# A change to a kernel

A Trainium2 kernel in raw Bass. Each change is traced through the code before it is run; then its result is given, and at the end why.

## The inputs

From the reference program:

~~~python
kernel_name = 'mk_gnn_resnorm_d2_gnn_r8_3ecc0a'
~~~

The reference program's inputs, by name, type and shape:

~~~text
x: float32 [6250, 128]
src: int32 [206250]
dst: int32 [206250]
edge_attr_128: float32 [206250, 128]
edge_attr_16: float32 [206250, 16]
edge_weight1: float32 [206250, 1]
L0_gnn_W_lin: float32 [128, 128]
L0_gnn_W_edge: float32 [128, 16]
L0_gnn_att_src: float32 [1, 4, 32]
L0_gnn_att_dst: float32 [1, 4, 32]
L0_gnn_att_edge: float32 [1, 4, 32]
L0_gnn_bias: float32 [128]
L0_gnn_ln_gamma: float32 [128]
L0_gnn_ln_beta: float32 [128]
L1_gnn_Wq: float32 [128, 128]
L1_gnn_Wk: float32 [128, 128]
L1_gnn_Wv: float32 [128, 128]
~~~

## The kernel

This version passes the check below. Parts that the changes do not touch are left out, as marked.

~~~python
import numpy as np
import concourse.bass as bass
from concourse import mybir
F32 = mybir.dt.float32
BF16 = mybir.dt.bfloat16
I32 = mybir.dt.int32
ALU = mybir.AluOpType
ACT = mybir.ActivationFunctionType
AX = mybir.AxisListType
P = 128
NODES, FEAT = 6250, 128
EDGES = 206250
HEADS0, HEADS1 = 4, 8
EDGE_DIM = 16
GROUP = 8
CHUNK_GROUPS = 12
CHUNK_TILES = GROUP * CHUNK_GROUPS
RUNS = P // HEADS0
RUN = CHUNK_TILES * P // RUNS
RUN_TILES = RUN // P
TILES = -(-EDGES // P)
CHUNKS = -(-TILES // CHUNK_TILES)
TILES0 = CHUNKS * CHUNK_TILES
GROUPS0 = TILES0 // GROUP
GROUPS1 = -(-TILES // GROUP)
LAST_TILES = TILES - (CHUNKS - 1) * CHUNK_TILES
LAST_GROUPS = -(-LAST_TILES // GROUP)
NODE_BLOCKS = -(-(NODES + P) // P)
NODE_ROWS = NODE_BLOCKS * P
MROW = FEAT + HEADS0
XROW = MROW + HEADS0
PARTS = 3
WIN = 42
KWIN = PARTS * WIN
PASS_MUL, PASS_SHIFT = 25, 10
MAX_PASSES = (NODES * PASS_MUL >> PASS_SHIFT) + 1
FIN = 4
FIN_NODES = FIN * P
# ... lines 39 to 44 stand in the diff
ROOT_MAGIC = 0x5F3759DF
SLOPE = 0.2
NEG = -1e30
assert LAST_MUL * FIN_LAST * P >= 1 << LAST_SHIFT
assert FIN_NODES == 1 << 9 and KWIN <= P and PASS_MUL * WIN >= 1 << PASS_SHIFT and GROUP * EDGE_DIM == P and CHUNKS % 2 == 1
assert RUN_TILES * RUNS == CHUNK_TILES and LAST_GROUPS % 2 == 0
def counter(eng, name):
    reg = eng.alloc_register(name)
    eng.reg_mov(reg, 0)
    return reg
def window_starts(eng, regs, base_row, first_group, pass_no):
    eng.reg_load(regs, base_row[0:1, bass.DynSlice(first_group, len(regs))])
    out = []
    for reg in regs:
        eng.reg_add(reg, reg, pass_no * WIN)
        eng.reg_alu(reg, reg, NODES, op=ALU.min)
        out.append(eng.snap(reg, min_val=0, max_val=NODES))
    return out
def rows_start(eng, reg, fin_row, slot, pass_no, nb):
    eng.reg_load(reg, fin_row[0:1, bass.DynSlice(slot, 1)])
    eng.reg_add(reg, reg, pass_no * (nb * P))
    eng.reg_alu(reg, reg, NODE_ROWS - nb * P, op=ALU.min)
    return eng.snap(reg, min_val=0, max_val=NODE_ROWS - nb * P)
# ... lines 68 to 74 stand in the diff
    def sb(name, shape, dt=F32):
        return nc.alloc_sbuf_tensor(name, shape, dt).ap()
    x_table = nc.dram_tensor("x_table", [NODE_ROWS, XROW], F32, kind="Internal").ap()
    ai_table = nc.dram_tensor("ai_table", [NODE_ROWS, PARTS, HEADS0], BF16, kind="Internal").ap()
    q_table = nc.dram_tensor("q_table", [NODE_ROWS, PARTS, FEAT], BF16, kind="Internal").ap()
# ... lines 80 to 82 left out
    iota_sb = sb("iota_sb", [P, WIN])
# ... lines 84 to 86 left out
    drel = sb("drel", [P, TILES0])
    base_sb = sb("base_sb", [1, GROUPS0], I32)
    passes_sb = sb("passes_sb", [P, 1], I32)
    fin_sb = sb("fin_sb", [1, CHUNKS], I32)
    rows_sb = sb("rows_sb", [P, 3 * FEAT])
    w_sb = sb("w_sb", [P, 3 * FEAT])
    sumT = sb("sumT", [P, NODE_ROWS])
# ... lines 94 to 99 stand in the diff
    node_pass = sb("node_pass", [P, 1])
    ring = sb("ring", [P, RING_COLS])
    work = sb("work", [P, 5 * GROUP * P])
    score = sb("score", [P, HEADS0, CHUNK_TILES])
    ahead = sb("ahead", [P, RUN])
    back = sb("back", [P, RUN])
    dst_pair = sb("dst_pair", [P, 2 * GROUP * P], I32)
    dst_all = [dst_pair[:, i * GROUP * P:(i + 1) * GROUP * P] for i in range(2)]
    idx_all = sb("idx_all", [P, 2 * CHUNK_TILES], I32)
    idx0 = [idx_all[:, i * CHUNK_TILES:(i + 1) * CHUNK_TILES] for i in range(2)]
# ... lines 110 to 113 left out
    dst_i = ring[:, 0:TILES0].bitcast(I32)
    base_i = ring[:, TILES0:TILES0 + GROUPS0].bitcast(I32)
    last_i = ring[:, TILES0 + GROUPS0:TILES0 + 2 * GROUPS0].bitcast(I32)
    span_i = ring[:, TILES0 + 2 * GROUPS0:TILES0 + 3 * GROUPS0].bitcast(I32)
    fin_i = ring[:, TILES0 + 3 * GROUPS0:TILES0 + 3 * GROUPS0 + CHUNKS + 1].bitcast(I32)
    fin_span = ring[:, TILES0 + 3 * GROUPS0 + 32:TILES0 + 3 * GROUPS0 + 32 + CHUNKS].bitcast(I32)
    fin_passes = ring[:, TILES0 + 3 * GROUPS0 + 60:TILES0 + 3 * GROUPS0 + 61].bitcast(I32)
    last_passes = ring[:, TILES0 + 3 * GROUPS0 + 61:TILES0 + 3 * GROUPS0 + 62].bitcast(I32)
    at = TILES0 + 3 * GROUPS0 + 64
# ... lines 123 to 140 left out
    ai_out = S("ai_out")
# ... lines 142 to 144 left out
    folded = S("folded")
    folded_sb = S("folded_sb")
    xT_in = [S(f"xT_in{i}") for i in range(3)]
    rows_made = S("rows_made")
    rows_copied = S("rows_copied")
# ... lines 150 to 155 stand in the diff
    PIECES = NODE_BLOCKS // (2 * PIECE_PAIRS)
    PIECE_NODES = 2 * PIECE_PAIRS * P
    LOADS = ((0, 1), (1, 3), (3, PIECES))
    assert PIECES * PIECE_NODES == NODE_ROWS and at + 4 * AI <= RING_COLS and at + 2 * AI >= CHUNK_TILES * XROW
    raw_rows = [work[:, t * FEAT:(t + 1) * FEAT] for t in range(2 * (GROUP * (WIN + MROW) + MROW) // FEAT)]
    raw_rows += [rest[:, t * FEAT:(t + 1) * FEAT] for rest in (ahead, back) for t in range(RUN_TILES)]
    assert RAW_TILES <= len(raw_rows) and RAW_TILES % RAW_BATCH == 0
    pair_ps = [psum[:, (2 + j) * 512:(2 + j) * 512 + 2 * W0] for j in range(PIECE_PAIRS)]
    def prepare_sync(sp):
        sp.dma_start(idx0[0], src_idx0[0, :, :]).then_inc(first_idx_in, 16)
        for to, of in ((w_lin_sb, w_lin), (att_sb, att), (rhs0[:, 0:FEAT], w_linT), (w_edge_sb, w_edge),
                       (att_edge_sb, att_edge), (own_tile_sb, own_tile)):
            sp.dma_start(to, of).then_inc(weights_in, 16)
        for i, (first, past) in enumerate(LOADS):
# ... lines 170 to 175 stand in the diff
            sp.dma_start(x_table[bass.DynSlice(i * PIECE_NODES, PIECE_NODES), :].rearrange("(b p) w -> p b w", p=P),
                         table_rows[:, bass.DynSlice(i * 2 * PIECE_PAIRS, 2 * PIECE_PAIRS), :]).then_inc(rows_out, 16)
        sp.wait_ge(ai_split, 1)
        sp.dma_start(ai_table.rearrange("(b p) s h -> p b (s h)", p=P), ai_parts.rearrange("p b s h -> p b (s h)"))\
          .then_inc(ai_out, 16)
    def prepare_gpsimd(pool):
        pool.wait_ge(first_idx_in, 16)
        for t in range(RAW_TILES):
            pool.indirect_dma_start(raw_rows[t], None, xpad, bass.IndirectOffsetOnAxis(idx0[0][:, t:t + 1], 0))\
                .then_inc(raw_in, 16)
        pool.wait_ge(rows_out, 16 * PIECES)
    def prepare_tensor(pe):
# ... lines 188 to 199 left out
        for load, (first, past) in enumerate(LOADS):
            pe.wait_ge(xT_in[load], 16)
            for i in range(first, past):
                piece(i)
    def prepare_scalar(act):
        for to, of in ((base_i, base_rep), (last_i, last_rep), (base_sb, base_row), (fin_sb, fin_row), (dst_i, dst_tile)):
            act.dma_start(to, of).then_inc(ints_in, 16)
        for to, of in ((ident_sb, ident), (iota_sb, iota), (sel_sb, sel), (sel_heads_sb, sel_heads), (fold_sb, fold), (node_col, node_of), (rows_sb, rows), (w_sb, wqkvT)):
# ... lines 208 to 216 left out
    def prepare_vector(dve):
# ... lines 218 to 223 left out
        dve.tensor_tensor(out=we_att.rearrange("p (t h) -> p t h", h=HEADS0),
                          in0=bank[1][:, 0:HEADS0].unsqueeze(1).to_broadcast([P, GROUP, HEADS0]),
                          in1=own_tile_sb.rearrange("p (t h) -> p t h", h=HEADS0), op=ALU.mult)
        with dve.Fori(0, PIECES) as i:
            for j in range(PIECE_PAIRS):
                dve.wait_ge(rows_copied, PIECE_PAIRS * (i + 1) + j + 1)
                dve.tensor_copy(ai_all[:, bass.DynSlice((i * PIECE_PAIRS + j) * 2 * HEADS0, 2 * HEADS0)]
# ... lines 231 to 235 left out
        for part in range(1, PARTS):
            dve.drain()
            dve.tensor_tensor(out=per_block(ai_rest if part == 1 else ai_all),
                              in0=per_block(ai_all if part == 1 else ai_rest),
                              in1=ai_parts[:, :, part - 1, :], op=ALU.subtract)
            dve.drain()
            last = dve.tensor_copy(ai_parts[:, :, part, :], per_block(ai_rest if part == 1 else ai_all))
# ... lines 243 to 246 left out
        dve.tensor_tensor(out=drel.rearrange("p (g t) -> p g t", t=GROUP),
                          in0=dst_i.rearrange("p (g t) -> p g t", t=GROUP),
                          in1=base_i.unsqueeze(2).to_broadcast([P, GROUPS0, GROUP]), op=ALU.subtract)
# ... lines 250 to 259 left out
        dve.memset(fin_i[:, CHUNKS:CHUNKS + 1], NODES + WIN)
        dve.tensor_copy(fin_i[:, 1:CHUNKS],
                        base_i.rearrange("p (s g) -> p s g", g=CHUNK_GROUPS)[:, 1:CHUNKS, 0])
# ... lines 263 to 271 left out
        dve.tensor_scalar(fin_passes, fin_passes, 9, None, ALU.arith_shift_right)
        dve.tensor_scalar(last_passes, last_passes, LAST_SHIFT, None, ALU.arith_shift_right)
        dve.drain()
        dve.tensor_tensor(out=fin_passes, in0=fin_passes, in1=last_passes, op=ALU.max)
        dve.drain()
# ... lines 277 to 283 stand in the diff
        rhs0=rhs0, raw_rows=raw_rows, raw_in=raw_in, prologue_over=prologue_over, ahead=ahead, back=back, score=score,
        we_att=we_att, ring=ring, idx0=idx0, idx_all=idx_all, idx0_in=idx0_in, idx1=idx1, work=work, dst_all=dst_all, dst_pair=dst_pair, psum=psum, bank=bank, wide=wide)
    first = layer0(nc, S, sb, shared)
    second = layer1(nc, S, sb, shared)
    with nc.Block() as block:
        @block.sync
        def _(eng):
            prepare_sync(eng)
            first[0](eng)
            second[0](eng)
        @block.gpsimd
        def _(eng):
            prepare_gpsimd(eng)
            first[1](eng)
            second[1](eng)
        @block.tensor
        def _(eng):
            prepare_tensor(eng)
            first[2](eng)
            second[2](eng)
        @block.scalar
        def _(eng):
            prepare_scalar(eng)
            first[3](eng)
            second[3](eng)
        @block.vector
        def _(eng):
            prepare_vector(eng)
            first[4](eng)
            second[4](eng)
def layer0(nc, S, sb, shared):
    k = shared
    GP = GROUP * P
    cut = [0]
    def part(cols):
        cut[0] += cols
        return k["work"][:, cut[0] - cols:cut[0]]
    onehot = [part(GROUP * WIN).rearrange("p (t n) -> p t n", t=GROUP) for _ in range(2)]
    message = [part(GROUP * MROW).rearrange("p (t f) -> p t f", t=GROUP) for _ in range(2)]
    sum_rows = [part(MROW)[0:WIN, :] for _ in range(2)]
    onehotT = [part(GP // 2).bitcast(BF16)[0:KWIN, :] for _ in range(2)]
    ROWS = CHUNK_GROUPS * HEADS0
    dst_scores = part(GP)[0:ROWS, :]
    assert cut[0] <= 5 * GP
# ... lines 328 to 335 left out
    assert used[0] <= cut[0] - GP
# ... lines 337 to 352 left out
    x_fin_used = S("x_fin_used")
# ... lines 354 to 361 left out
    q_part_copied = S("q_part_copied")
# ... lines 363 to 369 left out
    fin_written = S("fin_written")
    dst_all = k["dst_all"]
    ea_pair = [sb(f"ea_pair{i}", [P, 2, P]) for i in range(2)]
    idx = k["idx0"]
    runs_dst = sb("runs_dst", [P, RUN + 2], I32)
    ai_win = sb("ai_win", [KWIN, CHUNK_GROUPS * ROWS], BF16)
    zeros = sb("zeros", [1, 512], BF16)
    score = k["score"]
    iota_pass = k["bank"][3][:, 0:WIN]
    node_at = [k["bank"][3][0:KWIN, 64 + u:65 + u] for u in range(2)]
    ex_ps = k["bank"][3][:, P:P + HEADS0 * CHUNK_TILES].rearrange("p (h t) -> p h t", h=HEADS0)
# ... lines 381 to 385 left out
    assert used[0] + 5 * P <= cut[0] - GP
    carry = sb("carry", [1, HEADS0])
    x_rows = k["ring"][:, 0:2 * CHUNK_TILES * XROW].rearrange("p (t w) -> p t w", w=XROW)
    scores_ps = k["bank"][0][:, 0:CHUNK_TILES * HEADS0]
    dst_ps = k["wide"][0][0:ROWS, :]
    dst_turned = k["bank"][1][:, 0:GROUP * ROWS]
    runs_ps = k["bank"][1][:, 0:RUN]
    small_ps = k["bank"][2]
    rows_ps = [k["wide"][1][0:WIN, u * 512:u * 512 + MROW] for u in range(2)]
    sum_ps = [k["bank"][1 + u][:, 0:WIN] for u in range(2)]
# ... lines 396 to 401 stand in the diff
    ea_used = S("ea_used")
    ai_in = [S(f"ai_in{i}") for i in range(2)]
    dst_in = [S(f"dst_in{i}") for i in range(2)]
    dst_used = S("dst_used")
    onehotT_made = S("onehotT_made")
    scores_added = S("scores_added")
# ... lines 408 to 412 left out
    summed = S("summed")
# ... lines 414 to 418 left out
    dve_to_pe = S("dve_to_pe")
# ... lines 420 to 424 left out
    sp_gate = S("sp_gate")
# ... lines 426 to 431 left out
    dve_gate = S("dve_gate")
    act_gate = S("act_gate")
    HALF = CHUNK_GROUPS // 2
    RAW_STEPS = RAW_TILES // RAW_BATCH
    raw_ps = k["bank"][6]
    raw_made_ps = [k["bank"][bank][:, 0:2 * MROW].rearrange("p (b w) -> p b w", b=2) for bank in (7, 2)]
    STEPS = 5
    run_ends = [ahead[:, RUN - 1:RUN], cols[:, 0:1], cols[:, 1:2]]
    def on_sync(sp):
        wait_here(sp, k["prologue_over"], 1, sp_gate)
        passes = sp.value_load(k["passes_sb"][0:1, 0:1], min_val=1, max_val=MAX_PASSES)
        visit = counter(sp, "sp_visit0")
        regs = [sp.alloc_register(f"sp_base0{u}") for u in range(2)]
        fin_visit = counter(sp, "sp_fin_visit")
        fin_reg = sp.alloc_register("sp_fin")
        def finish(s, nb=FIN):
            with sp.Fori(0, passes) as r:
                v = sp.snap(fin_visit)
                start = rows_start(sp, fin_reg, k["fin_sb"], s, r, nb)
                sp.wait_ge(x_fin_used, v + 1)
                sp.dma_start(blocks(x_fin, nb), k["xpad"][bass.DynSlice(start, nb * P), :]
                             .rearrange("(b p) f -> p b f", p=P)).then_inc(x_fin_in, 16)
                sp.reg_add(fin_visit, fin_visit, 1)
        def next_indices(s):
# ... lines 456 to 494 stand in the diff
            elif t == 16:
                wait_here(pool, shifted, s, pool_gate)
            elif t == 20:
                wait_here(pool, msg_made, s * CHUNK_GROUPS - CHUNK_GROUPS + 1, pool_gate)
            elif t < 72:
                wait_here(pool, sum_rows_copied, s * CHUNK_GROUPS - CHUNK_GROUPS + (t - 20) // 4, pool_gate)
            elif t == 72:
                wait_here(pool, fin_turned, s, pool_gate)
            elif t == 92:
                wait_here(pool, q_part_copied, s + 1, pool_gate)
        def chunk(h, s, tiles, before, first=False):
            if not first:
# ... lines 507 to 512 stand in the diff
                                        bass.IndirectOffsetOnAxis(idx[h][:, t:t + 1], 0))\
                    .then_inc(gathered[h], 16)
                if t == 4 and before is not None:
                    pool.wait_ge(gathered[1 - h], before)
                    pool.sem_inc(chunk_ready, 1)
# ... lines 518 to 528 stand in the diff
        passes = pool.value_load(k["passes_sb"][0:1, 0:1], min_val=1, max_val=MAX_PASSES)
        with pool.Fori(0, passes) as r:
            for nth in range(2):
                wait_here(pool, var_made, 2 * r + nth + 1, pool_gate)
                root = rstd[nth][:, 0:FIN_LAST]
                pool.tensor_tensor(out=root, in0=root, in1=half_neg[:, 0:FIN_LAST], op=ALU.pow).then_inc(root_made, 1)
    def on_tensor(pe):
        wait_here(pe, k["prologue_over"], 1, pe_gate)
        passes = pe.value_load(k["passes_sb"][0:1, 0:1], min_val=1, max_val=MAX_PASSES)
        d_visit = counter(pe, "pe_d_visit0")
        fin_visit = counter(pe, "pe_fin_visit")
        c_visit = counter(pe, "pe_c_visit0")
        def open_scores():
            for half in range(2):
                pe.matmul(dst_ps[:, half * 512:(half + 1) * 512], zeros[:, 0:ROWS], zeros, start=True, stop=False)
        def edge_scores(d, g):
            e = g // 2 % 2
            pe.wait_ge(ea_in[e], 16 * (d * (HALF // 2) + g // 4 + 1))
            for u in range(2):
                last = pe.matmul(scores_ps[:, (g + u) * GROUP * HEADS0:(g + u + 1) * GROUP * HEADS0],
                                 ea_pair[e][:, u, :], k["we_att"], start=True, stop=True)
            last.then_inc(ea_used, 1)
        def scores_group(d, g):
            pe.wait_ge(onehotT_made, d * CHUNK_GROUPS + g + 1)
            pe.wait_ge(ai_in[g % 2], 16 * (d * HALF + g // 2 + 1))
            for half in range(2):
                last = pe.matmul(dst_ps[:, half * 512:(half + 1) * 512], ai_win[:, g * ROWS:(g + 1) * ROWS],
                                 onehotT[g % 2][:, half * 512:(half + 1) * 512], start=False, stop=False)
            last.then_inc(scores_added, 1)
        def close_scores(s):
            for half in range(2):
                last = pe.matmul(dst_ps[:, half * 512:(half + 1) * 512], zeros[:, 0:ROWS], zeros, start=False, stop=True)
            last.then_inc(scores_summed, 1)
            wait_here(pe, dst_copied, s + 1, pe_gate)
            for t in range(GROUP):
                last = pe.transpose(dst_turned[:, t * ROWS:(t + 1) * ROWS], dst_scores[:, t * P:(t + 1) * P],
                                    k["ident_sb"][0:ROWS, 0:ROWS])
            last.then_inc(dst_score_turned, 1)
        def maxima(s):
            pe.wait_ge(dve_to_pe, STEPS * s + 1)
# ... lines 569 to 572 left out
            pe.wait_ge(dve_to_pe, STEPS * s + 2)
# ... lines 574 to 576 left out
            wait_here(pe, dve_to_pe, STEPS * s + 3, pe_gate)
            pe.transpose(small_ps[:, 400:401], rowbuf[0:1, 3 * P:4 * P], k["ident_sb"][0:1, 0:1]).then_inc(pe_to_dve, 1)
            pe.wait_ge(dve_to_pe, STEPS * s + 4)
            pe.transpose(small_ps[0:1, 0:P], back[:, 0:1], k["ident_sb"]).then_inc(pe_to_dve, 1)
            wait_here(pe, dve_to_pe, STEPS * s + 5, pe_gate)
# ... lines 582 to 588 left out
        def raw_tiles():
            pe.wait_ge(k["raw_in"], 16 * RAW_TILES)
# ... lines 591 to 607 left out
        def turn_sums(c, g):
# ... lines 609 to 612 left out
            pe.transpose(den_ps[u], sum_rows[u][:, FEAT:MROW], ident).then_inc(summed, 1)
# ... lines 614 to 687 left out
    def on_scalar(act):
# ... lines 689 to 698 left out
        def raw_tiles():
            for i in range(RAW_STEPS):
# ... lines 701 to 703 left out
                for half, made in enumerate(raw_made_ps):
                    rows = x_rows[:, i * RAW_BATCH + 2 * half:i * RAW_BATCH + 2 * half + 2, :]
# ... lines 706 to 708 left out
        def copy_sums(groups):
            with act.Fori(0, passes) as r:
                c = act.snap(c_visit)
                for g in range(groups):
                    act.wait_ge(rows_summed, c + g + 1)
                    act.wait_ge(summed, c + g + 1)
                    act.activation(sum_rows[g % 2], rows_ps[g % 2], ACT.Copy).then_inc(sum_rows_copied, 1)
                act.reg_add(c_visit, c_visit, groups)
        wait_here(act, k["prologue_over"], 1, act_gate)
        passes = act.value_load(k["passes_sb"][0:1, 0:1], min_val=1, max_val=MAX_PASSES)
        c_visit = counter(act, "act_c_visit0")
        fin_visit = counter(act, "act_fin_visit")
        fin_reg = act.alloc_register("act_fin")
        def copy_query(v, nb):
            act.wait_ge(q_made, v + 1)
            act.activation(q_rows[:, 0:nb, 0, :], blocks(q_ps, nb), ACT.Copy).then_inc(q_part_copied, 1)
# ... lines 725 to 728 left out
        def finish_slot(s, r, last_slot):
# ... lines 730 to 733 left out
            rows_of = lambda table: table[bass.DynSlice(start, nodes), :].rearrange("(b p) f -> p b f", p=P)
            act.wait_ge(sums_added, act.snap(c_visit))
            act.activation(sT[:, 0:nodes], k["sumT"][:, bass.DynSlice(start, nodes)], ACT.Copy)
            act.activation(dT[:, 0:nodes], k["denT"][:, bass.DynSlice(start, nodes)], ACT.Copy).then_inc(sums_copied, 1)
# ... lines 738 to 748 left out
            if last_slot:
                for half, half_out in enumerate((kv_out, kv_last_out)):
# ... lines 751 to 753 left out
                    act.dma_start(k["kv_table"][bass.DynSlice(start + half * 2 * P, n * P), :]
# ... lines 755 to 765 left out
            act.dma_start(k["q_table"][bass.DynSlice(start, nodes), :, :].rearrange("(b p) s f -> p b (s f)", p=P),
# ... lines 767 to 772 left out
            act.sem_inc(fin_written, 1)
            act.reg_add(fin_visit, fin_visit, 1)
        def finish(s, last_slot=False):
            with act.Fori(0, passes) as r:
# ... lines 777 to 779 left out
        with act.Fori(0, CHUNKS - 1) as s:
            exponentials(s)
            copy_sums(CHUNK_GROUPS)
# ... lines 783 to 786 left out
        finish(CHUNKS - 1, True)
        act.sem_inc(first_over, 1)
    def on_vector(dve):
        wait_here(dve, k["prologue_over"], 1, dve_gate)
        passes = dve.value_load(k["passes_sb"][0:1, 0:1], min_val=1, max_val=MAX_PASSES)
# ... lines 792 to 797 stand in the diff
        dve.memset(zeros, 0.0)
        dve.memset(ai_win, 0.0).then_inc(zeros_set, 1)
        dve.memset(minus_one, -1.0)
        dve.memset(half_neg, -0.5)
# ... lines 802 to 808 stand in the diff
            dve.tensor_copy(k["node_pass"], k["node_col"])
            dve.tensor_copy(iota_pass, k["iota_sb"])
            dve.drain()
        def next_pass():
            dve.drain()
            for numbers in (k["node_pass"], iota_pass):
                dve.tensor_scalar(numbers, numbers, float(WIN), None, ALU.add)
            dve.drain()
        def scores_onehot(u, v, group):
            dve.tensor_scalar(node_at[u], k["node_pass"][0:KWIN, :], k["base_f"][0:KWIN, bass.DynSlice(group, 1)],
                              None, ALU.add)
            dve.drain()
            dve.wait_ge(dst_in[u], 16 * (v + 1))
            dve.wait_ge(scores_added, 2 * v + u + 1)
            dve.tensor_tensor(out=onehotT[u], in0=dst_all[u][0:KWIN, :], in1=node_at[u].to_broadcast([KWIN, GP]),
                              op=ALU.is_equal).then_inc(onehotT_made, 1)
            dve.drain().then_inc(dst_used, 1)
        def scores_so_far(s):
# ... lines 827 to 834 left out
            dve.wait_ge(dst_score_turned, s + 1)
            dve.tensor_copy(score.rearrange("p h (g t) -> p h g t", t=GROUP),
                            dst_turned.rearrange("p (t g h) -> p h g t", g=CHUNK_GROUPS, h=HEADS0))
            dve.drain()
            dve.tensor_tensor(out=score.rearrange("p h t -> p t h"), in0=score.rearrange("p h t -> p t h"),
# ... lines 840 to 845 stand in the diff
                              op=ALU.add)
            dve.drain()
            flat = score.rearrange("p h t -> p (h t)")
            dve.scalar_tensor_tensor(out=flat, in0=flat, scalar=SLOPE, in1=flat, op0=ALU.mult, op1=ALU.max)\
               .then_inc(dve_to_pe, 1)
            dve.wait_ge(pe_to_dve, 5 * s + 1)
            dve.tensor_tensor_scan(ahead, edge_change[:, 0:RUN], runs_ps, NEG, ALU.add, ALU.max).then_inc(dve_to_pe, 1)
            ends, pen, pen_back, into, over = (rowbuf[0:1, c * P:(c + 1) * P] for c in range(5))
            by_head = lambda row: row.rearrange("p (h c) -> p h c", h=HEADS0)
# ... lines 855 to 868 left out
            dve.tensor_copy(by_head(into)[:, :, 0:1], carry3).then_inc(dve_to_pe, 1)
# ... lines 870 to 877 left out
            dve.tensor_tensor_scan(*scan_back, NEG, ALU.add, ALU.max).then_inc(dve_to_pe, 1)
# ... lines 879 to 884 left out
            dve.memset(by_head(into)[:, :, RUNS - 1:RUNS], 2 * NEG).then_inc(dve_to_pe, 1)
# ... lines 886 to 894 left out
            dve.reg_load(regs[0], k["base_sb"][0:1, bass.DynSlice(s * CHUNK_GROUPS, 1)])
            first = dve.snap(regs[0], min_val=0, max_val=NODES)
            dve.wait_ge(exT_done, s + 1)
            column = k["sumT"][:, bass.DynSlice(first, 1)]
            dve.tensor_tensor(out=column, in0=column, in1=small_ps[:, 404:405], op=ALU.mult)
            column = k["denT"][:, bass.DynSlice(first, 1)]
            dve.tensor_tensor(out=column, in0=column, in1=small_ps[0:HEADS0, 406:407], op=ALU.mult)
            wait_here(dve, ex_copied, s + 1, dve_gate)
        def make(u, s, tile):
            dve.tensor_tensor(out=onehot[u], in0=iota_pass.unsqueeze(1).to_broadcast([P, GROUP, WIN]),
                              in1=k["drel"][:, bass.DynSlice(s * CHUNK_TILES + tile, GROUP)].unsqueeze(2)
                              .to_broadcast([P, GROUP, WIN]), op=ALU.is_equal)
            dve.tensor_tensor(
                out=message[u].rearrange("p t (f h) -> p t f h", h=HEADS0),
                in0=x_rows[:, bass.DynSlice((s % 2) * CHUNK_TILES + tile, GROUP), 0:MROW]
                .rearrange("p t (f h) -> p t f h", h=HEADS0),
                in1=ex_ps[:, :, bass.DynSlice(tile, GROUP)].rearrange("p h t -> p t h").unsqueeze(2)
                .to_broadcast([P, GROUP, MROW // HEADS0, HEADS0]),
                op=ALU.mult).then_inc(msg_made, 1)
        def add(u, start, group):
            dve.wait_ge(summed, group + 3)
            for sums, part in ((k["sumT"], sum_ps[u]), (k["denT"], den_ps[u])):
                window = sums[:, bass.DynSlice(start, WIN)]
                last = dve.tensor_tensor(out=window, in0=window, in1=part, op=ALU.add)
            last.then_inc(sums_added, 1)
        def roots(nth, times, by_pool):
# ... lines 921 to 924 left out
            wait_here(dve, root_made, times, dve_gate)
        def finish(s, by_pool=False):
# ... lines 927 to 929 left out
            bias, gamma, beta = (k["rows_sb"][:, i * FEAT:(i + 1) * FEAT].unsqueeze(1).to_broadcast([P, nb, FEAT])
                                 for i in range(3))
            with dve.Fori(0, passes) as r:
                v = dve.snap(fin_visit)
                wait_here(dve, fin_turned, v + 1, dve_gate)
# ... lines 935 to 938 left out
                dve.tensor_tensor(out=z.rearrange("p b (h d) -> p b h d", h=HEADS0),
                                  in0=y.rearrange("p b (d h) -> p b h d", h=HEADS0),
                                  in1=rden[:, 0:nb * HEADS0].rearrange("p (b h) -> p b h", h=HEADS0).unsqueeze(3)
                                  .to_broadcast([P, nb, HEADS0, FEAT // HEADS0]), op=ALU.mult)
# ... lines 943 to 957 left out
                wait_here(dve, fin_written, v + 1, dve_gate)
                dve.wait_ge(exp_made, v + 1)
                dve.scalar_tensor_tensor(out=x1s[:, 0:nodes], in0=e_ps[:, 0:nodes], scalar=1.0, in1=x_less[:, 0:nodes], op0=ALU.min, op1=ALU.add)\
                   .then_inc(x_fin_used, 1)
# ... lines 962 to 968 left out
                wait_here(dve, q_part_copied, v + 2, dve_gate)
# ... lines 970 to 975 left out
                dve.reg_add(fin_visit, fin_visit, 1)
        def messages(s):
            wait_here(dve, fin_written, dve.snap(fin_visit) + 1, dve_gate)
            first_pass()
            with dve.Fori(0, passes) as r:
                def pair(g, first):
# ... lines 982 to 985 left out
                    scores_onehot(0, d, (s + 1) * CHUNK_GROUPS + 2 * g)
                    if not first:
                        add(1, dve.snap(before, min_val=0, max_val=NODES), 2 * v - 1)
                    make(1, s, tile + GROUP)
                    scores_onehot(1, d, (s + 1) * CHUNK_GROUPS + 2 * g + 1)
                    starts = window_starts(dve, regs, k["base_sb"], s * CHUNK_GROUPS + 2 * g, r)
                    dve.reg_mov(before, starts[1])
# ... lines 993 to 1004 stand in the diff
            first_pass()
            with dve.Fori(0, passes) as r:
                done = 2 * dve.snap(c_visit)
                for g in range(LAST_GROUPS + 2):
                    if 2 <= g < LAST_GROUPS:
                        wait_here(dve, rows_summed, done + g - 1, dve_gate)
# ... lines 1011 to 1015 left out
                    if g == 1:
                        starts = window_starts(dve, last_regs, k["base_sb"], s * CHUNK_GROUPS, r)
                dve.reg_add(c_visit, c_visit, LAST_GROUPS // 2)
                next_pass()
        first_pass()
        with dve.Fori(0, passes) as r:
            with dve.Fori(0, HALF) as g:
# ... lines 1023 to 1025 left out
                dve.reg_add(d_visit, d_visit, 1)
            next_pass()
        dve.memset(k["denT"], 0.0)
        dve.memset(x_rows[:, 0:RAW_TILES, FEAT:MROW], 1.0)
        dve.wait_ge(raw_made, RAW_STEPS)
        scores_so_far(0)
        with dve.Fori(0, CHUNKS - 1) as s:
# ... lines 1033 to 1048 left out
def inverse_root(dve, root, var, scratch):
# ... lines 1050 to 1054 left out
    dve.tensor_scalar(root.bitcast(I32), root.bitcast(I32), 1, None, ALU.arith_shift_right)
    dve.drain()
    dve.tensor_scalar(root.bitcast(I32), root.bitcast(I32), -1, ROOT_MAGIC, ALU.mult, ALU.add)
# ... lines 1058 to 1065 left out
def layer1(nc, S, sb, shared):
    k = shared
    GP = GROUP * P
    PAIR_TILES = 2 * GROUP
    BUFS = 3
    PAIRS = GROUPS1 // 2
    CHUNK_PAIRS = CHUNK_GROUPS // 2
    TAIL_PAIRS = PAIRS - CHUNK_PAIRS * (CHUNKS - 1)
    LAST_PAIR_TILES = TILES - (PAIRS - 1) * PAIR_TILES
    LAST_TILES_OF = (GROUP, LAST_PAIR_TILES - GROUP)
    assert PAIRS * 2 == GROUPS1 and 0 < LAST_TILES_OF[1] <= GROUP and CHUNK_PAIRS % (2 * BUFS) == 0 and 2 < TAIL_PAIRS <= CHUNK_PAIRS
    cut = [0]
    def part(cols):
# ... lines 1079 to 1081 left out
    kv = [tiles3(part(4 * GP)) for _ in range(BUFS)]
    w = [part(2 * GP) for _ in range(2)]
# ... lines 1084 to 1116 left out
    dst_in = S("dst1_in")
# ... lines 1118 to 1121 left out
    summed = S("summed1")
# ... lines 1123 to 1134 left out
    dve_gate = S("dve1_gate")
    pool_gate = S("pool1_gate")
    sp_gate = S("sp1_gate")
    MSG_CREDIT = BUFS
    def on_sync(sp):
        passes = sp.value_load(k["passes_sb"][0:1, 0:1], min_val=1, max_val=MAX_PASSES)
        due = counter(sp, "sp_due1")
        sp.reg_add(due, due, 1)
        regs = [sp.alloc_register(f"sp_base1{u}") for u in range(CHUNK_GROUPS)]
        def chunk(c, pairs):
            sp.reg_load(regs[:2 * pairs], k["base_sb"][0:1, bass.DynSlice(CHUNK_GROUPS * c, 2 * pairs)])
            for i in range(pairs):
                e = i % 2
                first_group = CHUNK_GROUPS * c + 2 * i
                turn = sp.snap(due)
                sp.wait_ge(onehotT_made, turn)
                sp.dma_start(dst_pair, k["dst_row"][0:1, bass.DynSlice(first_group * GP, 2 * GP)]
                             .to_broadcast([P, 2 * GP])).then_inc(dst_in, 16)
                sp.wait_ge(q_spread, turn)
                for u in range(2):
                    start = sp.snap(regs[2 * i + u], min_val=0, max_val=NODES)
                    sp.dma_start(q_win[e][u], k["q_table"][bass.DynSlice(start, WIN), :, :].rearrange("n s f -> (n s) f"))\
                      .then_inc(q_in[e], 16)
                sp.wait_ge(q_used, turn)
                sp.dma_start(by_group(w[e]), k["ea"][bass.DynSlice(first_group, 2), :, :].rearrange("g p n -> p g n"))\
                  .then_inc(w_in[e], 16)
                sp.reg_add(due, due, 1)
        wait_here(sp, msg_made, MSG_CREDIT, sp_gate)
        sp.dma_start(idx, k["src_tile"]).then_inc(idx_in, 16)
        sp.wait_ge(k["first_over"], 1)
        with sp.Fori(0, passes) as r:
            wait_here(sp, msg_made, sp.snap(due) + (MSG_CREDIT - 1), sp_gate)
            wait_here(sp, base_moved, r + 1, sp_gate)
# ... lines 1168 to 1170 left out
    def on_gpsimd(pool):
# ... lines 1172 to 1175 left out
        def pair(p):
            n = pool.snap(done)
            wait_here(pool, msg_made, n + p + MSG_CREDIT - BUFS + 1, pool_gate)
            for t in range(PAIR_TILES):
                if t == SUMS_DUE:
                    wait_here(pool, summed, n + p + 2, pool_gate)
# ... lines 1182 to 1187 left out
                pool.indirect_dma_start(kv[p % BUFS][:, t, :], None, k["kv_table"][0:NODES + WIN, :],
                                        bass.IndirectOffsetOnAxis(index[:, tile:tile + 1], 0))\
                    .then_inc(last_kv_in[t // GROUP] if p == PAIRS - 1 else kv_in[p % BUFS], 16)
# ... lines 1191 to 1202 left out
    def on_tensor(pe):
# ... lines 1204 to 1212 left out
        def sums(n, e):
# ... lines 1214 to 1218 left out
            last.then_inc(summed, 1)
        def last_sums(n, e, r):
            wait_here(pe, rows_made, pe.snap(fin_visit) + 1, pe_gate)
            pe.wait_ge(last_made, r + 1)
            for u in range(2):
# ... lines 1224 to 1229 left out
                last.then_inc(last_summed if u == 0 else summed, 1)
# ... lines 1231 to 1239 left out
        def chunk(pairs, slot_due, last_chunk=False, r=None):
            n = pe.snap(done)
            for i in range(pairs):
                if not last_chunk or i + 1 < pairs:
                    pe.wait_ge(q_used, n + i + 3)
                    spread((i + 1) % 2)
                if slot_due and i == 0:
                    finish()
                if last_chunk and i + 1 == pairs:
                    last_sums(n + i, i % 2, r)
                else:
                    sums(n + i, i % 2)
            pe.reg_add(done, done, pairs)
# ... lines 1253 to 1260 left out
    def on_scalar(act):
# ... lines 1262 to 1268 left out
        def finish(s, due, nb=FIN):
            with act.Fori(0, passes) as r:
# ... lines 1271 to 1275 left out
                wait_here(act, added, act.snap(done) + due, act_gate)
                act.wait_ge(fin_turned, v + 1)
                act.activation(sT[:, 0:nb * P], k["sumT"][:, bass.DynSlice(start, nb * P)], ACT.Copy).then_inc(sums_copied, 1)
# ... lines 1279 to 1293 left out
    def on_vector(dve):
        passes = dve.value_load(k["passes_sb"][0:1, 0:1], min_val=1, max_val=MAX_PASSES)
        due = counter(dve, "dve_due1")
# ... lines 1297 to 1302 left out
        regs = [dve.alloc_register(f"dve_base1{u}") for u in range(CHUNK_GROUPS)]
# ... lines 1304 to 1314 left out
        def make_onehotT(e, uses, spread_due):
            dve.reg_add(dst_due, dst_due, 16)
            dve.wait_ge(dst_in, dve.snap(dst_due))
# ... lines 1318 to 1320 left out
            dve.tensor_tensor(out=by_group(onehotT), in0=by_group(dst_pair)[0:KWIN, :, :],
                              in1=node_at.unsqueeze(2).to_broadcast([KWIN, 2, GP]), op=ALU.is_equal).then_inc(onehotT_made, 1)
# ... lines 1323 to 1329 left out
        def last_pair(e, buf, group, uses, turn, r, sums_of):
# ... lines 1331 to 1359 left out
            dve.wait_ge(summed, turn)
# ... lines 1361 to 1364 left out
        def finish(last_slot=False):
            nb = FIN_LAST if last_slot else FIN
            nodes = nb * P
            with dve.Fori(0, passes) as r:
                v = dve.snap(fin_visit)
                v_last = dve.snap(last_visit)
                wait_here(dve, x1_in, 16 * (v + 1), dve_gate)
                wait_here(dve, fin_turned, v + 2, dve_gate)
# ... lines 1373 to 1376 left out
                if last_slot:
                    dve.tensor_scalar(rstd[:, 0:nb], mv[:, 0:nb, 1], LN_EPS, None, ALU.add).then_inc(var_made, 1)
                    wait_here(dve, pool_root_made, v_last + 1, dve_gate)
# ... lines 1380 to 1385 left out
        def chunk(c, pairs, r, first_chunk=False, last_chunk=False):
# ... lines 1387 to 1389 left out
            for i in range(pairs):
                e, buf = i % 2, i % BUFS
                group = CHUNK_GROUPS * c + 2 * i
# ... lines 1393 to 1401 left out
                if adding:
                    dve.wait_ge(summed, turn)
# ... lines 1404 to 1415 left out
                dve.scalar_tensor_tensor(
                    out=by_tile, in0=by_tile, scalar=(FEAT // HEADS1) ** -0.5,
                    in1=edge_w[:, bass.DynSlice(group * GROUP, PAIR_TILES)].unsqueeze(2).to_broadcast([P, PAIR_TILES, HEADS1]),
                    op0=ALU.mult, op1=ALU.mult)
                if not last_chunk or i + 1 < pairs:
                    make_onehot(1 - e, group + 2)
                dve.drain()
                dve.tensor_tensor(
                    out=message[e].rearrange("p t (h d) -> p t h d", h=HEADS1),
                    in0=kv[buf][:, :, FEAT:].rearrange("p t (h d) -> p t h d", h=HEADS1),
                    in1=by_tile.unsqueeze(3).to_broadcast([P, PAIR_TILES, HEADS1, FEAT // HEADS1]),
                    op=ALU.mult).then_inc(msg_made, 1)
                dve.reg_add(due, due, 1)
                if not last_chunk or i + 2 < pairs:
                    make_onehotT(e, even_odd[e] + i // 2 + 1, dve.snap(due))
                if i == 0 and not first_chunk:
                    finish()
            for u in range(2):
                dve.reg_mov(held[u], regs[2 * pairs - 2 + u])
            dve.reg_add(kv_uses[0], kv_uses[0], -(-pairs // BUFS))
            dve.reg_add(kv_uses[1], kv_uses[1], pairs // BUFS)
            for e in range(2):
                dve.reg_add(w_uses[e], w_uses[e], (pairs + 1 - e) // 2)
        with dve.Fori(0, passes) as r:
# ... lines 1440 to 1447 left out
            make_onehotT(1, before[1], dve.snap(due))
            chunk(0, CHUNK_PAIRS, r, first_chunk=True)
            with dve.Fori(1, CHUNKS - 1) as c:
                chunk(c, CHUNK_PAIRS, r)
            chunk(CHUNKS - 1, TAIL_PAIRS, r, last_chunk=True)
# ... lines 1453 to 1456 left out
            dve.wait_ge(summed, dve.snap(due))
# ... lines 1458 to 1460 left out
            for numbers in (k["node_pass"], iota_pass):
                dve.tensor_scalar(numbers, numbers, float(WIN), None, ALU.add)
            dve.tensor_scalar(k["base_sb"], k["base_sb"], WIN, NODES, ALU.add, ALU.min).then_inc(base_moved, 1)
            dve.drain()
    return on_sync, on_gpsimd, on_tensor, on_scalar, on_vector
def kernel(x, src, dst, edge_attr_128, edge_attr_16, edge_weight1, L0_gnn_W_lin, L0_gnn_W_edge,
# ... lines 1467 to 1473 left out
    slots = TILES0 * P
    turned = lambda v: v.reshape(CHUNKS, CHUNK_TILES, P).transpose(0, 2, 1)
    src_p = np.concatenate([src, np.zeros(slots - EDGES, i32)])
    dst_p = np.concatenate([dst, np.full(slots - EDGES, NODES, i32)])
# ... lines 1478 to 1481 left out
    xpad = np.concatenate([x, np.zeros((NODE_ROWS - NODES, FEAT), f32)])
    per_chunk = dst_p.reshape(CHUNKS, RUNS, RUN)
    around = np.concatenate([np.array([-1], i32), dst_p, np.array([-1], i32)])
    runs = np.stack([around[n * RUN:n * RUN + RUN + 2] for n in range(CHUNKS * RUNS)])
    dst_runs = np.tile(runs.reshape(CHUNKS, 1, RUNS, RUN + 2), (1, HEADS0, 1, 1)).reshape(CHUNKS, P, RUN + 2)
    group_ends = dst_p.reshape(GROUPS0, GROUP * P)
    def by_head(vector):
        v = np.asarray(vector).reshape(HEADS0, -1)
        m = np.zeros((HEADS0, v.shape[1], HEADS0), f32)
        for h in range(HEADS0):
            m[h, :, h] = v[h]
        return m.reshape(-1, HEADS0)
    sel4 = np.zeros((P, HEADS0), f32)
    sel4[np.arange(HEADS0) * RUNS, np.arange(HEADS0)] = 1
    arrays = {
# ... lines 1497 to 1502 stand in the diff
        "last_rep": np.broadcast_to(group_ends[:, -1], (P, GROUPS0)),
        "base_row": group_ends[:, 0].reshape(1, GROUPS0),
        "dst_row": dst_p.reshape(1, -1),
        "ea_turned": ea16.reshape(GROUPS0, GROUP, P, EDGE_DIM).transpose(0, 1, 3, 2).reshape(GROUPS0, P, P),
        "ea": ea.reshape(GROUPS1, GROUP, P, FEAT).transpose(0, 2, 1, 3).reshape(GROUPS1, P, GROUP * FEAT), "ew": ew.reshape(GROUPS1 * GROUP, P).T,
        "w_linT": np.asarray(L0_gnn_W_lin).T[:, np.arange(FEAT).reshape(HEADS0, -1).T.ravel()], "w_lin": np.asarray(L0_gnn_W_lin),
# ... lines 1509 to 1511 left out
        "rows": np.broadcast_to(np.concatenate([np.asarray(v) for v in (L0_gnn_bias, L0_gnn_ln_gamma, L0_gnn_ln_beta)]),
                                (P, 3 * FEAT)),
        "ident": np.eye(P, dtype=f32),
        "fin_row": np.concatenate([np.zeros(1, i32), group_ends[CHUNK_GROUPS::CHUNK_GROUPS, 0]]).reshape(1, CHUNKS),
        "node_of": (np.arange(P) // PARTS).astype(f32).reshape(P, 1),
        "own_tile": np.kron(np.eye(GROUP, dtype=f32), np.ones((EDGE_DIM, HEADS0), f32)),
        "iota": np.broadcast_to(np.arange(WIN, dtype=f32), (P, WIN)),
# ... lines 1519 to 1527 left out
    program(nc, **args)
    r = run_bass_kernel_spmd(nc, [{f"{name}_dram": a for name, a in arrays.items()}], core_ids=[0])
    return r.results[0]["out_dram"][:NODES]
~~~

## The check

Each version is built for the chip and then run in the instruction-level simulator with its race detector on. The run must end, and the outputs must be finite and agree with the reference within bounds. A version can fail by a data race, a semaphore race, a deadlock, NaN or inf, wrong values, a read of memory that it has not written, or a refusal by the build. The simulator fills memory that was never written with NaN and refuses most reads of bytes that still belong to an earlier tile.

## Change 1, to the kernel above

~~~diff
--- before.py
+++ after.py
@@ -39,6 +39,8 @@
 FIN_LAST = 3
 LAST_MUL, LAST_SHIFT = 43, 14
 RING_COLS = 2 * CHUNK_TILES * XROW
+FETCHED = LAST_TILES - 1
+FETCH_A_GROUP = 6
 RAW_TILES = 28
 RAW_BATCH = 4
 LN_EPS = 1e-5
@@ -68,7 +70,7 @@
 def wait_here(eng, sem, value, gate):
     eng.wait_ge(sem, value)
     eng.sem_inc(gate, 1)
-def program(nc, xT, xpad, src_idx0, src_tile, dst_tile, dst_row, dst_runs, base_rep, last_rep, base_row,
+def program(nc, xT, xpad, src_idx0, fetched_src, src_tile, dst_tile, dst_row, dst_runs, base_rep, last_rep, base_row,
             ea_turned, ea, ew, w_linT, w_lin, att, w_edge, att_edge, wqkvT, rows, fin_row, ident, iota, node_of, own_tile, sel, sel_heads, fold,
             out):
     S = nc.alloc_semaphore
@@ -94,6 +96,7 @@
     den_cols = sb("den_cols", [P, NODE_ROWS])
     denT = den_cols[0:HEADS0, :]
     idx1 = den_cols[:, 0:GROUPS1 * GROUP].bitcast(I32)
+    fetched_idx = den_cols[32:33, 0:(CHUNKS - 1) * P].bitcast(I32)
     we_att = sb("we_att", [P, GROUP * HEADS0])
     base_f = sb("base_f", [P, GROUPS0])
     node_col = sb("node_col", [P, 1])
@@ -150,6 +153,7 @@
     rows_out = S("rows_out")
     ones_set = S("ones_set")
     first_idx_in = S("first_idx_in")
+    fetched_idx_in = S("fetched_idx_in")
     raw_in = S("raw_in")
     prologue_over = S("prologue_over")
     PIECE_PAIRS = 5
@@ -170,6 +174,7 @@
             pieces = slice(first * PIECE_NODES, past * PIECE_NODES)
             sp.dma_start(xT_sb[:, pieces], xT[:, pieces]).then_inc(xT_in[i], 16)
         sp.dma_start(idx0[1], src_idx0[1, :, :]).then_inc(idx0_in, 16)
+        sp.dma_start(fetched_idx, fetched_src).then_inc(fetched_idx_in, 16)
         sp.wait_ge(ones_set, 1)
         with sp.Fori(0, PIECES) as i:
             sp.wait_ge(rows_copied, PIECE_PAIRS * (i + 2))
@@ -277,7 +282,7 @@
         dve.tensor_tensor(out=passes_sb, in0=passes_sb, in1=fin_passes, op=ALU.max).then_inc(prologue_over, 1)
     shared = dict(
         x_table=x_table, ai_table=ai_table, q_table=q_table, kv_table=kv_table, xpad=xpad,
-        ai_out=ai_out, src_idx0=src_idx0, src_tile=src_tile, dst_row=dst_row, dst_runs=dst_runs, ea_turned=ea_turned,
+        ai_out=ai_out, src_idx0=src_idx0, fetched_idx=fetched_idx, fetched_idx_in=fetched_idx_in, src_tile=src_tile, dst_row=dst_row, dst_runs=dst_runs, ea_turned=ea_turned,
         ea=ea, ew=ew, x1_table=x1_table, fin_sb=fin_sb, rows_sb=rows_sb, w_sb=w_sb, out=out, ident_sb=ident_sb, iota_sb=iota_sb,
         node_col=node_col, node_pass=node_pass, sel_sb=sel_sb, sel_heads_sb=sel_heads_sb, fold_sb=fold_sb,
         drel=drel, base_f=base_f, base_sb=base_sb, passes_sb=passes_sb, sumT=sumT, denT=denT,
@@ -396,6 +401,8 @@
     den_ps = [k["bank"][1 + u][0:HEADS0, P:P + WIN] for u in range(2)]
     idx_in = k["idx0_in"]
     gathered = [S(f"gathered{i}") for i in range(2)]
+    fetched = [S(f"fetched{i}") for i in range(2)]
+    FIRST_ROWS = CHUNK_GROUPS * FETCH_A_GROUP
     chunk_ready = S("chunk_ready")
     rows_released = S("rows_released")
     ea_in = [S(f"ea_in{i}") for i in range(2)]
@@ -456,39 +463,62 @@
             sp.wait_ge(chunk_ready, s)
             sp.dma_start(k["idx_all"][:, bass.DynSlice((s + 1) % 2 * CHUNK_TILES, CHUNK_TILES)],
                          k["src_idx0"][bass.DynSlice(s + 1, 1), :, :].rearrange("o p n -> (o p) n")).then_inc(idx_in, 16)
-        def chunk(s):
+        row_regs = [sp.alloc_register(f"sp_row0{u}") for u in range(4 * FETCH_A_GROUP)]
+        def load_indices(s, first_row, rows):
+            sp.reg_load(row_regs[:rows], k["fetched_idx"][0:1, bass.DynSlice(s * P - P + first_row, rows)])
+        def fetch(s, t, u):
+            row = sp.snap(row_regs[u], min_val=0, max_val=NODES - 1)
+            sp.dma_start(x_rows[t:t + 1, bass.DynSlice(s % 2 * CHUNK_TILES + FETCHED, 1), :].rearrange("p o w -> p (o w)"),
+                         k["x_table"][bass.DynSlice(row, 1), :]).then_inc(fetched[0 if t < FIRST_ROWS else 1], 16)
+        def group_loads(s, v, group, start, u):
+            sp.wait_ge(dst_used, 2 * v + u + 1)
+            sp.dma_start(dst_all[u], k["dst_row"][0:1, bass.DynSlice((s * CHUNK_GROUPS + group) * GP, GP)]
+                         .to_broadcast([P, GP])).then_inc(dst_in[u], 16)
+            sp.wait_ge(scores_added, 2 * v + u + 1)
+            sp.dma_start(ai_win[:, group * (ROWS + HEADS0):group * (ROWS + HEADS0) + HEADS0],
+                         k["ai_table"][bass.DynSlice(start, WIN), :, :].rearrange("n s h -> (n s) h")).then_inc(ai_in[u], 16)
+        def chunk(s, fetching):
             sp.wait_ge(runs_used, s + 1)
             sp.dma_start(runs_dst, k["dst_runs"][bass.DynSlice(s, 1), :, :].rearrange("o p n -> (o p) n"))\
               .then_inc(runs_in, 16)
+            if fetching:
+                wait_here(sp, rows_released, s + 1, sp_gate)
             with sp.Fori(0, passes) as r:
-                with sp.Fori(0, HALF // 2) as i:
+                for i in range(HALF // 2):
+                    if fetching:
+                        load_indices(s, 4 * i * FETCH_A_GROUP, 4 * FETCH_A_GROUP)
                     for e in range(2):
                         v = sp.snap(visit)
-                        first_group = s * CHUNK_GROUPS + 4 * i + 2 * e
+                        group = 4 * i + 2 * e
                         sp.wait_ge(ea_used, v + 1)
-                        sp.dma_start(ea_pair[e], k["ea_turned"][bass.DynSlice(first_group, 2), :, :]
+                        sp.dma_start(ea_pair[e], k["ea_turned"][bass.DynSlice(s * CHUNK_GROUPS + group, 2), :, :]
                                      .rearrange("g p e -> p g e")).then_inc(ea_in[e], 16)
-                        starts = window_starts(sp, regs, k["base_sb"], first_group, r)
+                        starts = window_starts(sp, regs, k["base_sb"], s * CHUNK_GROUPS + group, r)
                         for u in range(2):
-                            sp.wait_ge(dst_used, 2 * v + u + 1)
-                            sp.dma_start(dst_all[u], k["dst_row"][0:1, bass.DynSlice((first_group + u) * GP, GP)]
-                                         .to_broadcast([P, GP])).then_inc(dst_in[u], 16)
-                            sp.wait_ge(scores_added, 2 * v + u + 1)
-                            sp.dma_start(ai_win[:, bass.DynSlice((4 * i + 2 * e + u) * (ROWS + HEADS0), HEADS0)],
-                                         k["ai_table"][bass.DynSlice(starts[u], WIN), :, :].rearrange("n s h -> (n s) h"))\
-                              .then_inc(ai_in[u], 16)
+                            group_loads(s, v, group + u, starts[u], u)
+                            if fetching:
+                                for n in range(FETCH_A_GROUP):
+                                    fetch(s, (group + u) * FETCH_A_GROUP + n, (2 * e + u) * FETCH_A_GROUP + n)
                         sp.reg_add(visit, visit, 1)
+        def fetch_rest(s):
+            for first in range(FIRST_ROWS, P, len(row_regs)):
+                rows = min(len(row_regs), P - first)
+                load_indices(s, first, rows)
+                for u in range(rows):
+                    fetch(s, first + u, u)
         sp.wait_ge(zeros_set, 1)
         sp.wait_ge(k["ai_out"], 16)
-        chunk(0)
+        chunk(0, False)
+        sp.wait_ge(k["fetched_idx_in"], 16)
         with sp.Fori(1, CHUNKS) as s:
             next_indices(s)
-            chunk(s)
+            chunk(s, True)
             finish(s - 1)
+            fetch_rest(s)
         finish(CHUNKS - 1, FIN_LAST)
     def on_gpsimd(pool):
-        ALL = 16 * CHUNK_TILES
-        RAW = 16 * RAW_TILES
+        FIRST = 16 * (CHUNK_TILES - RAW_TILES)
+        ALL = 16 * (CHUNK_TILES - 1)
         def follow(t, s):
             if t < 16:
                 wait_here(pool, dve_to_pe, STEPS * s - STEPS + (2 if t == 8 else 4), pool_gate)
@@ -507,6 +537,8 @@
                 wait_here(pool, idx_in, 16 * s, pool_gate)
                 wait_here(pool, rows_released, s + 1, pool_gate)
             for t in range(RAW_TILES if first else 0, tiles):
+                if t == FETCHED and not first:
+                    continue
                 if t >= 8 and t % 4 == 0 and not first:
                     follow(t, s)
                 pool.indirect_dma_start(x_rows[:, h * CHUNK_TILES + t, :], None, k["x_table"],
@@ -518,11 +550,11 @@
         chunk(0, 0, CHUNK_TILES, None, True)
         PAIRS = CHUNKS // 2 - 1
         with pool.Fori(0, PAIRS) as i:
-            chunk(1, 2 * i + 1, CHUNK_TILES, ALL * (i + 1) - RAW)
+            chunk(1, 2 * i + 1, CHUNK_TILES, FIRST + ALL * i)
             chunk(0, 2 * i + 2, CHUNK_TILES, ALL * (i + 1))
-        chunk(1, CHUNKS - 2, CHUNK_TILES, ALL * (PAIRS + 1) - RAW)
+        chunk(1, CHUNKS - 2, CHUNK_TILES, FIRST + ALL * PAIRS)
         chunk(0, CHUNKS - 1, LAST_TILES, ALL * (PAIRS + 1))
-        pool.wait_ge(gathered[0], ALL * (PAIRS + 1) + 16 * LAST_TILES - RAW)
+        pool.wait_ge(gathered[0], FIRST + ALL * PAIRS + 16 * (LAST_TILES - 1))
         pool.sem_inc(chunk_ready, 1)
         pool.wait_ge(idx_in, 16 * CHUNKS)
         wait_here(pool, k["prologue_over"], 1, pool_gate)
@@ -792,6 +824,10 @@
         d_visit = counter(dve, "dve_d_visit0")
         fin_visit = counter(dve, "dve_fin_visit")
         c_visit = counter(dve, "dve_c_visit0")
+        fetch_due = [counter(dve, f"dve_fetch_due0{i}") for i in range(2)]
+        CREDIT = 16
+        for due in fetch_due:
+            dve.reg_add(due, due, CREDIT)
         regs = [dve.alloc_register(f"dve_base0{u}") for u in range(2)]
         last_regs = [dve.alloc_register(f"dve_last0{u}") for u in range(LAST_GROUPS)]
         before = dve.alloc_register("dve_base_before0")
@@ -802,7 +838,7 @@
         dve.memset(carry, NEG)
         dve.memset(cols, 0.0)
         for credit, n in ((rows_released, 2), (ea_used, 2), (dst_used, 2), (scores_added, 2), (runs_used, 1),
-                          (summed, 2), (x_fin_used, 1), (fin_written, 1), (q_part_copied, 1)):
+                          *((part, CREDIT) for part in fetched), (summed, 2), (x_fin_used, 1), (fin_written, 1), (q_part_copied, 1)):
             dve.sem_inc(credit, n)
         def first_pass():
             dve.drain()
@@ -840,6 +876,8 @@
                               in1=scores_ps.rearrange("p (t h) -> p t h", h=HEADS0), op=ALU.add)
             dve.drain()
         def maxima(s):
+            for i in range(2):
+                wait_here(dve, fetched[i], dve.snap(fetch_due[i]), dve_gate)
             dve.wait_ge(chunk_ready, s + 1)
             dve.tensor_tensor(out=score.rearrange("p h t -> p t h"), in0=score.rearrange("p h t -> p t h"),
                               in1=x_rows[:, bass.DynSlice((s % 2) * CHUNK_TILES, CHUNK_TILES), MROW:XROW],
@@ -993,12 +1031,14 @@
                     add(0, starts[0], 2 * v)
                     dve.reg_add(c_visit, c_visit, 1)
                     dve.reg_add(d_visit, d_visit, 1)
+                dve.reg_add(fetch_due[0], fetch_due[0], 16 * FIRST_ROWS)
                 pair(0, True)
                 with dve.Fori(1, CHUNK_GROUPS // 2) as g:
                     pair(g, False)
                 dve.drain()
                 add(1, dve.snap(before, min_val=0, max_val=NODES), 2 * dve.snap(c_visit) - 1)
                 next_pass()
+            dve.reg_add(fetch_due[1], fetch_due[1], 16 * (P - FIRST_ROWS))
             dve.drain().then_inc(rows_released, 1)
         def last_messages(s):
             wait_here(dve, fin_written, dve.snap(fin_visit) + 1, dve_gate)
@@ -1497,6 +1537,7 @@
         "xT": xpad.T, "xpad": xpad,
         "src_idx0": np.concatenate([turned(src_p), turned(src_p)[:1]]),
         "src_tile": src_p[:slots1].reshape(GROUPS1 * GROUP, P).T,
+        "fetched_src": src_p.reshape(TILES0, P)[FETCHED::CHUNK_TILES][1:].reshape(1, -1),
         "dst_tile": dst_p.reshape(TILES0, P).T,
         "dst_runs": dst_runs,
         "base_rep": np.broadcast_to(group_ends[:, 0], (P, GROUPS0)),
~~~

### Trace

**Step 1. Hunks in order.**
- Constants: `FETCHED = LAST_TILES - 1`, `FETCH_A_GROUP = 6`.
- A new input `fetched_src`; a view `fetched_idx` on partition 32 of `den_cols`; semaphore `fetched_idx_in`; a load in `prepare_sync`; entries in `shared`.
- Layer 0: semaphores `fetched[0..1]` and `FIRST_ROWS`.
- SP: 24 `row_regs`, `load_indices`, `fetch`, `group_loads`, an unrolled `chunk(s, fetching)`, a new wait on `rows_released`, and `fetch_rest`.
- Pool: tile `FETCHED` skipped after chunk 0; the thresholds on `gathered` recomputed.
- DVE: `fetch_due` counters, credits of 16 on both `fetched` semaphores, two waits in `maxima`, register additions in `messages`.
- Host: the array `fetched_src`.

**Step 2. Constants and the host array.** TILES = 1612, CHUNKS = 17, TILES0 = 1632, LAST_TILES = 1612 − 1536 = 76, so FETCHED = 75 and FIRST_ROWS = 12·6 = 72. `[FETCHED::CHUNK_TILES]` takes tiles 75, 171, …, 1611, which is 17 rows; `[1:]` leaves 16, giving 16·128 = 2048 values. The view is `(CHUNKS - 1) * P` = 2048 columns. For s = 1, `s * P - P` is 0, which is tile 171 = 96 + 75. For s = 16 the last index is 1920 + 127 = 2047. Padding indices are 0, a valid table row. All shapes agree.

**Step 3. Do the fetches cover every row once in a pass?** In the loop the row is `(group + u) * 6 + n` with group = 4i + 2e, which is 24i + (2e + u)·6 + n. The register is (2e + u)·6 + n, loaded from first row 24i. i = 0 gives 0..23, i = 1 gives 24..47, i = 2 gives 48..71. `fetch_rest` loads at 72 (24 rows), 96 (24) and 120 (8), ending at 127. The destination column is tile 75 of half `s % 2`. Coverage is exact. The new `ai_win` column, `group * 52`, ends at 11·52 + 4 = 576, the buffer's 12·48 width.

**Step 4. Who writes the index bytes before the read?** `sp.dma_start(fetched_idx, fetched_src).then_inc(fetched_idx_in, 16)` writes them, and `sp.wait_ge(k["fetched_idx_in"], 16)` stands before the first `load_indices`. `denT` covers partitions 0–3 only, so `dve.memset(k["denT"], 0.0)` does not touch partition 32. Layer 1's load of `idx` is issued by SP after its last register load. Other uses of `den_cols` in the prologue are not printed. The number of registers one `reg_load` may take, and SP's register supply, are not stated by the Trainium skill.

**Step 5. Is `x_table` complete when SP reads it?** Pool executes `pool.wait_ge(rows_out, 16 * PIECES)` and increments `chunk_ready` later. SP's `next_indices(1)` waits `chunk_ready` ≥ 1 before the first fetch. The dependency is carried across engines, so the read is ordered.

**Step 6. Is the destination free?** SP waits `rows_released` ≥ s + 1. The credit is 2 and each `messages` adds 1, so the wait for chunk s means `messages(s - 2)` has ended; that was the last reader of half `s % 2`. The drain carries the increment. This closes the write-after-read question.

**Step 7. Pool counts.** Chunk 0 gathers 96 − 28 = 68 tiles: FIRST = 16·68. Later full chunks gather 95. Chunk 1 waits FIRST on `gathered[0]`; chunk 2 waits ALL on `gathered[1]`; chunk 15 waits FIRST + 7·ALL (chunks 0, 2, …, 14); chunk 16 waits 8·ALL. The last wait is FIRST + 7·ALL + 16·75. All match. t = 75 is not a multiple of 4, so no `follow` is lost.

**Step 8. Can the new waits deadlock?** `chunk(s)` needs `messages(s - 2)`, while `messages(s - 1)` is what consumes its loads, so that wait is met. `maxima(s)` needs `fetch_rest(s)`, behind `finish(s - 1)` on SP. With one pass that finish waits only for DVE's finish(s − 2). Pool's t = 92 step already holds chunk s for `q_part_copied` ≥ s + 1, so `maxima(s)` stood behind finish(s − 1) anyway. No cycle is visible in the printed lines.

**Step 9. Do the fetched totals agree?** With one pass, `maxima(0)` waits 16, the DVE's own credit. `messages(0)` raises the dues to 16 + 1152 and 16 + 896, exactly chunk 1's 72 and 56 transfers. At s = 16 they are 18448 and 14352. The totals are right.

**Step 10. Can chunk s + 1's increments meet the wait meant for chunk s?** `fetched[0]` has no parity, unlike `gathered[h]` or `ea_in[e]`. The question is whether SP can start chunk s + 1's fetches before DVE passes `wait_here(dve, fetched[i], …)` of `maxima(s)`. Gates in SP's order, for s = 1 and chunk 2, beside `ea_used` ≥ v + 1, whose credit of 2 likewise lets groups 0 and 1 pass without `messages(1)`:
- `chunk_ready` ≥ 2: Pool increments it at t = 4 of its chunk 2, before any `follow`, needing `gathered[1]` and `rows_released` ≥ 3, hence `messages(0)` only.
- `runs_used` ≥ 3: the increments are in left-out lines. `runs_dst` feeds `edge_change`, but whether its release is in `scores_so_far` or `maxima` is not shown.
- `rows_released` ≥ 3: `messages(0)`, before `maxima(1)`.
- `dst_used` ≥ 2v + u + 1 and `scores_added` ≥ 2v + u + 1: both carry credit 2, so groups 0 and 1 pass without `messages(1)`.

Thus no printed gate makes chunk 2's first twelve fetches follow the wait in `maxima(1)`. SP never waits for `fetched[0]` itself.

**Step 11. What follows.** The wait in `maxima(1)` is `fetched[0]` ≥ 1168. If one of chunk 1's 72 transfers is still landing, a chunk 2 transfer on the same semaphore can supply the missing increments. The Trainium skill's DMA page states this hazard: two DMAs in flight on one semaphore can fill each other's count, and issue order on a queue is not completion order. The wait for `fetched[0]` in `maxima(1)` could then pass before that transfer has landed. The destination halves differ, so the two fetches themselves do not collide; the fault is in the wait.

**Step 12. Does `fetched[1]` share it?** `fetch_rest(s + 1)` stands behind all of `chunk(s + 1)`, whose later groups need `dst_used` from `messages(s)`, after `maxima(s)`. That one is ordered. A second pass would also rewrite the first 72 rows with no wait for `fetched[0]` between the writes, but only if `passes` exceeds 1; a window of 42 nodes against about 31 per group makes one pass likely.

**Step 13. Weighing.** Indices, counts, table readiness and buffer release close. The open fault is `fetched[0]`: one semaphore for consecutive chunks, with two groups of lookahead allowed by credits. It depends on the unseen place of `runs_used`; a release inside `maxima` after the wait would close it. The forecast is a semaphore race, with that uncertainty.

Verdict before the run: it fails with a semaphore race (chance of passing: 38 in 100).

### Result

The version failed with a semaphore race.

~~~text
SemaphoreRace: SP (I-457) increments semaphore 143:fetched0 from 1168 to 1184 and is not ordered after DVE (I-13017)'s wait for it >= 1168, which can be met by SP (I-457) (incremented it to 32), SP (I-470) (incremented it to 48), SP (I-483) (incremented it to 64), SP (I-496) (incremented it to 80), SP (I-509) (incremented it to 96), SP (I-522) (incremented it to 112), SP (I-551) (incremented it to 128), SP (I-564) (incremented it to 144), SP (I-577) (incremented it to 160), SP (I-590) (incremented it to 176), SP (I-603) (incremented it to 192), SP (I-616) (incremented it to 208), SP (I-671) (incremented it to 224), SP (I-684) (incremented it to 240), SP (I-697) (incremented it to 256), SP (I-710) (incremented it to 272), SP (I-723) (incremented it to 288), SP (I-736) (incremented it to 304), SP (I-765) (incremented it to 320), SP (I-778) (incremented it to 336), SP (I-791) (incremented i
~~~

## Trying a fix

Step 10 found this fault. DVE's wait for `fetched[0]` >= 1168 in `maxima(1)` is 16 + 16·72. The increment from 1168 to 1184 by I-457 is chunk 2's row 0, and the cut list shows I-457 again as chunk 1's first, to 32. SP must first await chunk 1's transfers.

~~~diff
--- before.py
+++ after.py
@@ -465,4 +465,6 @@
                          k["src_idx0"][bass.DynSlice(s + 1, 1), :, :].rearrange("o p n -> (o p) n")).then_inc(idx_in, 16)
         row_regs = [sp.alloc_register(f"sp_row0{u}") for u in range(4 * FETCH_A_GROUP)]
+        landed = counter(sp, "sp_fetch_landed")
+        sp.reg_add(landed, landed, 16)
         def load_indices(s, first_row, rows):
             sp.reg_load(row_regs[:rows], k["fetched_idx"][0:1, bass.DynSlice(s * P - P + first_row, rows)])
@@ -485,4 +487,7 @@
                 wait_here(sp, rows_released, s + 1, sp_gate)
             with sp.Fori(0, passes) as r:
+                if fetching:
+                    wait_here(sp, fetched[0], sp.snap(landed), sp_gate)
+                    sp.reg_add(landed, landed, 16 * FIRST_ROWS)
                 for i in range(HALF // 2):
                     if fetching:
~~~

SP's wait for 16, 1168, 2320 and so on orders each batch after every increment that the preceding DVE wait counts. It awaits only the credit and SP's earlier transfers, so it adds no cycle, and it also separates repeated passes. `fetched[1]` stays ordered through `dst_used`. The risks are one more SP register and a fault hidden behind the first, such as a left-out use of `den_cols`. Passing is likelier than not. Chance of passing: 80 in 100.

The patched version passed the check.

The run confirms that SP's wait for the counts of earlier passes orders the next increments of `fetched[0]`; no chip ran the patched version. The patch cures the fault. It gives up overlap: SP issues a pass's first fetch, and the loads behind it, only after the earlier first 72 rows have landed. "SP must first await" is too strong: ordering these increments after DVE's wait also serves. The order between repeated passes was not tested alone.

## Why change 1 failed

An increment that a wait for at least a count did not count is safe when it is ordered after the wait, or after the increments that the wait counted. The checker's message applies this rule to `fetched[0]`, which had neither order.

No chip was run; the Trainium skill's DMA page says DMAs in flight on one semaphore can fill each other's count. Before the change, layer 0's gathers alternated between the two `gathered[h]` by chunk, and reuse of a half waited for `rows_released`.

The trace in hindsight. The forecast was right, and step 10 decided it. Its doubt over `runs_used`, which rests on left-out lines, is settled: that gate does not order the pair.
Step 10, "hence `messages(0)` only", is false: completing `gathered[1]` also needs chunk 1's `follow` waits, such as `q_part_copied` ≥ 2 at t = 92. These do not wait for `maxima(1)`, whose own wait for `chunk_ready` ≥ 2 needs them.
Step 8, "Pool's t = 92 step already holds chunk s", is false for s = 16: that chunk has 76 tiles, so t stops at 75. Its deadlock check also rested on left-out lines.
Step 12's rewrite in a second pass is ordered in the patched version, since SP's wait stands inside the loop over `passes`.

To carry over. When DMAs of successive chunks move onto one counting semaphore, check that the next chunk's first increment is ordered after the previous chunk's wait, or after the increments which that wait counts; a release of the destination buffer two chunks back gives neither order.
